# A change to a kernel

A Trainium2 kernel in raw Bass. Each change is traced through the code before it is run; then its result is given, and at the end why.

## The inputs

From the reference program:

~~~python
kernel_name = 'mk_gnn_ffn_d2_gnn_r8_e70db1'
~~~

The reference program's inputs, by name, type and shape:

~~~text
x: float32 [6250, 256]
src: int32 [206250]
dst: int32 [206250]
edge_type_500: int32 [206250]
L0_gnn_W1: float32 [256, 256]
L0_gnn_W2: float32 [256, 256]
L0_gnn_b: float32 [256]
L0_ffn_weight: float32 [256, 256]
L0_ffn_bias: float32 [256]
L1_gnn_relation_emb: float32 [500, 256]
L1_gnn_msg_w: float32 [4, 64, 64]
L1_gnn_msg_b: float32 [4, 64]
L1_gnn_upd_w: float32 [4, 64, 64]
L1_gnn_upd_b: float32 [4, 64]
L1_gnn_gate_w: float32 [1, 256]
L1_gnn_gate_b: float32 [1]
L1_ffn_attention_mask: float32 [8, 1, 1, 512]
L1_ffn_wr: float32 [256, 1]
L1_ffn_br: float32 [1]
L1_ffn_w1: float32 [256, 1024]
L1_ffn_b1: float32 [1024]
L1_ffn_w2: float32 [1024, 256]
L1_ffn_b2: float32 [256]
~~~

## The kernel

This version passes the check below. Parts that the changes do not touch are left out, as marked.

~~~python
import concourse.bass as bass
from concourse import mybir
from contextlib import ExitStack
F32 = mybir.dt.float32
BF16 = mybir.dt.bfloat16
F16 = mybir.dt.float16
I32 = mybir.dt.int32
ALU = mybir.AluOpType
ACT = mybir.ActivationFunctionType
AX = mybir.AxisListType.X
P = 128
N = 6250
D = 256
E = 206250
R = 500
H = 1024
NB = -(-N // P)
TAIL = N - (NB - 1) * P
W = 260
DW = D + 1
C = 35
WIN = C * P
SLOTS = NB * C
GRAN = 15
NP = 125
PER = E // NP
GROUPS = PER // GRAN
RG = 18
SG = 7
SPB = C // SG
EV = (C + 1) // 2
OD = C // 2
GR = 6
QG = EV // GR
RK = 4
RP = R // RK
EPB = 2 * QG
OPB = -(-OD // 2)
HT = H // P
HG = 30
HN = PER // HG
TC = -(-SLOTS // P)
TOP = N // 2 - 1
CB = -(-TOP // P)
CTAIL = TOP - (CB - 1) * P
FI = CB // 2 + 1
OUT_OF_REACH = 1 << 13
DIGITS = 10
TRIALS = 7
COUNTS = DIGITS + 3
EPS = 1e-5
UT = E // NP
SK = 3
U = 7
G = 8
class Chain:
    def __init__(self, eng, sem):
        self.eng, self.sem, self.base, self.n = eng, sem, 0, 0
    def __call__(self, ins):
        self.n += 1
        ins.then_inc(self.sem, 1)
        self.eng.wait_ge(self.sem, self.base + self.n)
    def enter(self, step, per):
        self.start, self.per = (self.base, self.n), per
        self.base, self.n = self.start[0] + self.start[1] + step * per, 0
    def leave(self, steps):
        assert self.n == self.per, (self.n, self.per)
        self.base, self.n = self.start[0] + self.start[1] + steps * self.per, 0
def program(nc, x, src, dst, etype, w1_0, w2_0, b_0, wf, bf, rel, msg_w, msg_b, upd_w, upd_b,
            gate_w, gate_b, wr, br, w1, b1, w2, b2, out):
    ctx = ExitStack()
    with ctx:
        def sb(name, shape, dt=F32):
            return ctx.enter_context(nc.sbuf_tensor(name, shape, dt))
        def sem(name):
            return ctx.enter_context(nc.semaphore(name))
        t1_d = nc.dram_tensor("t1_d", (NB * P, W), F32).ap()
        t2_d = nc.dram_tensor("t2_d", (NB * P, W), F32).ap()
        types_d = nc.dram_tensor("types_d", (SLOTS, P), F16).ap()
        rel_d = nc.dram_tensor("rel_d", (NB * QG, P, GR * DW), F32).ap()
        relw_d = nc.dram_tensor("relw_d", (R, DW), F32).ap()
        acc_d = nc.dram_tensor("acc_d", (NB * P, W), F32).ap()
        h_d = nc.dram_tensor("h_d", (NB * P, W), F32).ap()
        X = sb("X", [P, NB, D])
        accf = sb("accf", [P, NB * W])
        work = sb("work", [P, RG * W + 2 * GR * DW + GR * P + RK * GR * P])
        srci = sb("srci", [P, SLOTS], I32)
        dstf = sb("dstf", [P, SLOTS])
        both = sb("both", [P, 4 * 2 * D])
        sel = both[:, 0:2 * SG * P].rearrange("p (h j e) -> p h j e", h=2, e=P)
        zst = both[:, 0:4 * D].rearrange("p (r d) -> p r d", r=2)
        zts = both[:, 4 * D:8 * D].rearrange("p (r d) -> p r d", r=2)
        acc = accf[:, :].rearrange("p (b w) -> p b w", w=W)
        gath = work[:, 0:RG * W].rearrange("p (k w) -> p k w", w=W)
        o = RG * W
        relg = work[:, o:o + 2 * GR * DW].rearrange("p (h j w) -> p h j w", h=2, w=DW)
        types_h = work[:, o:o + TC * P // 2].bitcast(F16).rearrange("p (c e) -> p c e", e=P)
        o += 2 * GR * DW
        types_w = work[:, o:o + GR * P].bitcast(F16).rearrange("p (h n) -> p h n", h=2)
        types = types_w[:, :, :].rearrange("p h (j e) -> p h j e", e=P)
        o += GR * P
        oht = work[:, o:o + RK * GR * P].bitcast(BF16).rearrange("p (h t j e) -> p h t j e", h=2, t=RK, e=P)
        u_rows, u_rel, u_old = gath[0:NP, 0, :], gath[0:NP, 1, :], gath[0:NP, 2, :]
        u_edge = gath[0:NP, 3, :].bitcast(I32)[:, P:P + 3]
        u_dst = gath[0:NP, 3, :].bitcast(I32)[:, 0:NP]
        u_dstf, u_own = gath[0:NP, 4, 0:NP], gath[0:NP, 4, P:P + 1]
        src_n = work[0:NP, 0:PER].bitcast(I32)
        o = PER
        dst_n = work[0:NP, o:o + PER + 1].bitcast(I32)
        o += PER + 2
        hhi = work[0:NP, o:o + PER // 2].bitcast(BF16)
        o += PER // 2
        hlo = work[0:NP, o:o + PER // 2].bitcast(BF16)
        o += PER // 2
        ohlo = work[0:NP, o:o + HG * P].bitcast(BF16).rearrange("p (r l t) -> p r l t", r=2, l=P)
# ... lines 116 to 126 left out
        typf = accf[:, o + SLOTS:o + 2 * SLOTS]
        descent = dstf[0:NP, 0:PER]
        rel_sb = sel[:, :, :, :].rearrange("p h j e -> p (h j e)")[:, 0:RK * DW].rearrange("p (k w) -> p k w", w=DW)
        dsti = dstf[:, :].bitcast(I32)
        o = 2 * H
        f1 = work[:, 0:o].rearrange("p (t n) -> p t n", t=2)
        f2 = work[:, o:o + HT * D].rearrange("p (t n) -> p t n", t=HT)
        o += HT * D
        hid = work[:, o:o + 2 * HT * 2 * P].rearrange("p (r t n) -> p r t n", r=2, t=HT)
        o = 2 * H + HT * D
        place_lo = work[:, o:o + NB * P // 2].bitcast(BF16).rearrange("p (b l) -> p b l", l=P)
        o += NB * P // 2
        place_w = work[:, o:o + NB * CB].bitcast(BF16).rearrange("p (b q h) -> p b q h", q=2, h=CB)
        o += NB * CB
        place_hi = work[:, o:o + NB * CB // 2 + 1].bitcast(BF16)[:, 0:NB * CB].rearrange("p (b h) -> p b h", h=CB)
        hg = accf[:, 0:CB * W].rearrange("p (c w) -> p c w", w=W)
        base = X[:, 0:CB, :]
        relb = sb("relb", [P, 3, RK, DW + 1], BF16)
        tid = sb("tid", [P, RK])
        gw = sb("gw", [P, D])
        gprod = sb("gprod", [P, 2, D])
        gb = sb("gb", [P, 1])
        glog = sb("glog", [P, RK])
        ident = sb("ident", [P, P])
        ones = sb("ones", [P, P])
        iof = sb("iof", [P, P])
        iob = sb("iob", [P, P], BF16)
        zb = sb("zb", [P, P], BF16)
        w1s = sb("w1s", [P, 2, D])
        w2s = sb("w2s", [P, 2, D])
# ... lines 157 to 213 left out
        psE = ctx.enter_context(nc.psum_tensor("psE", [P, 4, 512], F32))
        psT = ctx.enter_context(nc.psum_tensor("psT", [P, 2, 512], F32))
        psY = ctx.enter_context(nc.psum_tensor("psY", [P, 2, 512], F32))
        psR = [psT[:, 0, :], psT[:, 1, :], psY[:, 0, :], psY[:, 1, :]]
# ... lines 218 to 255 left out
        s_pe = sem("s_pe")
# ... lines 257 to 303 left out
        s_rl = [sem(f"s_rl{h}") for h in range(2)]
# ... lines 305 to 311 left out
        def steps(eng, step):
            first = 3
            turns = (NB - first) // G
            for j in range(first):
                step(j, j % 2)
            with eng.Fori(0, turns) as i:
                for k in range(G):
                    step(first + G * i + k, (first + k) % 2)
            for j in range(first + G * turns, NB + 3):
                step(j, j % 2)
        def there(j):
            return not isinstance(j, int) or 0 <= j < NB
        block = ctx.enter_context(nc.Block())
        def loads(layer, b, k):
            r = k % RG
            per = 2 if r + RG < C else 1
            return (layer * NB + b) * per + k // RG + 1
        def group(layer, b, q):
            return (layer * NB + b) * QG + q
        def members(layer, q):
            return min(GR, (OD if layer else EV) - GR * q)
        def relations(layer, b, j):
            return layer * NB * EV + (OD if layer else EV) * b + j + 1
        half = RG // 2
        pairs = [list(range(j, min(j + 2, end))) for lo, end in ((0, half), (half, OD)) for j in range(lo, end, 2)]
        pair_of = {j: i for i, p in enumerate(pairs) for j in p}
        def bank(layer, b, j):
            return (j + j // half + 2 * (b % 2)) % 4 if layer else (EV * b + j) % 4
        @block.sync
        def _(sp):
# ... lines 342 to 345 left out
            sp.dma_start(dst_n[0:NP - 1, PER:PER + 1], dst.rearrange("(p e) -> p e", e=PER)[1:NP, 0:1],
                         allow_slow_non_contiguous=True).then_inc(s_dst, 16)
            sp.dma_start(rel_sb[0:RP, :, 0:D], rel.rearrange("(k p) d -> p k d", k=RK)).then_inc(s_gw, 16)
            sp.dma_start(gw[:, :], gate_w.broadcast_to([P, D])).then_inc(s_gw, 16)
            sp.dma_start(gb[:, :], gate_b.rearrange("(o d) -> o d", o=1).broadcast_to([P, 1])).then_inc(s_gw, 16)
            sp.dma_start(X[:, 0:NB - 1, :], x[0:(NB - 1) * P, :].rearrange("(b p) d -> p b d", p=P)).then_inc(s_x, 16)
            sp.dma_start(X[0:TAIL, NB - 1, :], x[(NB - 1) * P:N, :]).then_inc(s_x, 16)
            sp.wait_ge(s_relw, 1)
            sp.dma_start(relw_d.rearrange("(k p) d -> p k d", k=RK), rel_sb[0:RP, :, :]).then_inc(s_relwd, 16)
            sp.wait_ge(s_tp, 1)
            for c in range(NB // U):
# ... lines 357 to 367 left out
            def table(layer, dram):
                for c in range(NB // 7):
                    sp.wait_ge(s_trow, layer * NB + 7 * (c + 1))
                    sp.dma_start(dram.rearrange("(b p) w -> p b w", p=P)[:, 7 * c:7 * c + 7, :],
                                 acc[:, 7 * c:7 * c + 7, :]).then_inc(s_td, 16)
            def load_types(layer, b, q):
                g, n = group(layer, b, q), members(layer, q)
                row = layer * NB * EV + (OD if layer else EV) * b + GR * q
                if g >= 2:
                    sp.wait_ge(s_oht, g - 1)
                sp.dma_start(types_w[0:RP, g % 2, 0:n * P], types_d[row:row + n, :].rearrange(
                    "(o s) e -> o (s e)", o=1).broadcast_to([RP, n * P])).then_inc(s_tb[g % 2], 16)
            def store_rows(b, q):
                g = group(0, b, q)
                sp.wait_ge(s_relc, GR * (g + 1))
                sp.dma_start(rel_d[g, :, :], relg[:, g % 2, :, :].rearrange("p j w -> p (j w)")).then_inc(s_rst[g % 2], 16)
            def load_rows(b, q):
                g = group(0, b, q)
                if g >= 2:
                    sp.wait_ge(s_pe, 2 * (g - 1))
                sp.dma_start(relg[:, g % 2, :, :].rearrange("p j w -> p (j w)"), rel_d[g, :, :]).then_inc(s_rl[g % 2], 16)
            def unordered(layer):
                sp.load(any_drop, unsorted[0:1, 0:1])
                with sp.If_ne(any_drop, 0):
                    sp.wait_ge(s_uzero, layer + 1)
                    sp.dma_start(acc_d.rearrange("(b p) w -> p b w", p=P), acc[:, :, :]).then_inc(s_uacc, 16)
                    sp.wait_ge(s_uacc, 32 * layer + 16)
                    with sp.Fori(0, UT // SK) as i:
                        for k in range(SK):
                            e0 = (SK * i + k) * NP
                            for n, a in enumerate((src, dst, etype)):
                                sp.dma_start(u_edge[:, n:n + 1], a[bass.ds(e0, NP)].rearrange("(e o) -> e o", o=1),
                                             allow_slow_non_contiguous=True).then_inc(s_uload[k], 16)
                            sp.dma_start(u_dst, dst[bass.ds(e0, NP)].rearrange("(o e) -> o e", o=1).broadcast_to(
                                [NP, NP])).then_inc(s_uload[k], 16)
                            sp.wait_ge(s_uput[k], 16 * (layer * (UT // SK) + i) + 16)
                            sp.sem_inc(s_utile, 1)
                    sp.dma_start(acc[:, :, :], acc_d.rearrange("(b p) w -> p b w", p=P)).then_inc(s_uacc, 16)
                    sp.wait_ge(s_uacc, 32 * layer + 32)
# ... lines 407 to 419 left out
            load_types(1, 0, 1)
            sp.wait_ge(s_rst[0], 16 * (NB * QG - NB * QG // 2))
            sp.wait_ge(s_rst[1], 16 * (NB * QG // 2))
            load_rows(0, 0)
            load_rows(0, 1)
# ... lines 425 to 432 left out
            sp.wait_ge(s_mm, 2 * SLOTS)
            sp.wait_ge(s_oht, 2 * NB * QG)
            sp.dma_start(f1, w1.rearrange("(t p) n -> p t n", p=P)).then_inc(s_fw, 16)
            sp.dma_start(f2, w2.rearrange("(t p) n -> p t n", p=P)).then_inc(s_fw, 16)
# ... lines 437 to 443 left out
            sp.wait_ge(s_out, 16 * (NB // 7 + 1))
            sp.wait_ge(s_put, 16 * CB)
        @block.gpsimd
        def _(pool):
# ... lines 448 to 452 left out
            pool.memset(zb[:, :], 0.0).then_inc(s_const, 1)
            pool.iota(counted, [[1, P], [0, HG]], base=0, channel_multiplier=0, allow_small_or_imprecise_dtypes=True).then_inc(s_const, 1)
            pool.memset(tri[:, :], 1.0).then_inc(s_pool, 1)
            pool.iota(valid[:, :], [[P, NB]], base=0, channel_multiplier=1, allow_small_or_imprecise_dtypes=True).then_inc(s_const, 1)
            pool.iota(shift[:, :], [[-3, DIGITS]], base=3 * (DIGITS - 1), channel_multiplier=0).then_inc(s_const, 1)
            pool.iota(digit[:, :], [[1, TRIALS]], base=1, channel_multiplier=0).then_inc(s_const, 1)
            pool.iota(tid[:, :], [[RP, RK]], base=0, channel_multiplier=1, allow_small_or_imprecise_dtypes=True).then_inc(s_const, 1)
            pool.wait_ge(s_pool, 2)
            pool.affine_select(out=tri[:, :], in_=tri[:, :], compare_op=ALU.is_gt, fill=0.0, base=0,
# ... lines 462 to 464 left out
            def gathers(layer, table):
                for b in range(NB):
                    for k in range(C):
                        if k >= RG:
                            pool.wait_ge(s_mm, layer * SLOTS + C * b + k - RG + 1)
                        elif b > 0:
                            last = k + RG if k + RG < C else k
                            pool.wait_ge(s_mm, layer * SLOTS + C * (b - 1) + last + 1)
                        n = C * b + k
                        pool.indirect_dma_start(gath[:, k % RG, :], None, table, bass.IndirectOffsetOnAxis(
                            ap=srci[:, n:n + 1], axis=0)).then_inc(s_g[k % RG], 16)
            any_drop = pool.alloc_register("any_drop_pool")
            def unordered(layer, table):
                pool.load(any_drop, unsorted[0:1, 0:1])
                with pool.If_ne(any_drop, 0):
                    with pool.Fori(0, UT // SK) as i:
                        for k in range(SK):
                            n = layer * (UT // SK) + i
                            pool.wait_ge(s_uload[k], 64 * n + 64)
                            pool.sem_inc(s_turn, 1)
                            pool.wait_ge(s_td, 16 * (NB // 7) * (1 + layer))
                            pool.indirect_dma_start(u_rows, None, table, bass.IndirectOffsetOnAxis(
                                ap=u_edge[:, 0:1], axis=0)).then_inc(s_urows[k], 16)
                            if layer == 1:
                                pool.wait_ge(s_relwd, 16)
                                pool.indirect_dma_start(u_rel[:, 0:DW], None, relw_d, bass.IndirectOffsetOnAxis(
                                    ap=u_edge[:, 2:3], axis=0)).then_inc(s_urows[k], 16)
                            pool.wait_ge(s_uto, layer * UT + SK * i + k + 1)
                            pool.sem_inc(s_turn, 1)
                            pool.wait_ge(s_uacc, 32 * layer + 16)
                            pool.indirect_dma_start(u_old, None, acc_d, bass.IndirectOffsetOnAxis(
                                ap=u_edge[:, 1:2], axis=0)).then_inc(s_uold[k], 16)
                            pool.wait_ge(s_uadd, layer * UT + SK * i + k + 1)
                            pool.sem_inc(s_turn, 1)
                            pool.wait_ge(s_uacc, 32 * layer + 16)
                            pool.indirect_dma_start(acc_d, bass.IndirectOffsetOnAxis(ap=u_edge[:, 1:2], axis=0),
                                                    u_old, None).then_inc(s_uput[k], 16)
# ... lines 502 to 526 left out
            for k in range(4):
                pool.wait_ge(s_base[k], 16 * -(-(CB - k) // 4))
            for c in range(CB):
                rows = P if c < CB - 1 else CTAIL
                pool.wait_ge(s_fo, c + 3)
                pool.indirect_dma_start(out, bass.IndirectOffsetOnAxis(ap=picked[0:rows, c:c + 1], axis=0),
                                        base[0:rows, c, :], None).then_inc(s_put, 16)
        @block.tensor
        def _(pe):
# ... lines 536 to 543 left out
            pe.wait_ge(s_cnt, 1)
            nc.tensor.matmul(psY[:, 1, 0:NB + 2], ones[0:NP, :], cnt[0:NP, :], start=True, stop=True).then_inc(s_lo, 1)
            for n in range(HN):
                pe.wait_ge(s_oh, n + 1)
# ... lines 548 to 553 left out
            for c in range(TC):
# ... lines 555 to 557 left out
                pe.wait_ge(s_sc, c + 1)
                nc.tensor.transpose(psT[0:w, c % 2, 0:P], typf[:, P * c:P * c + w], ident[:, :]).then_inc(s_st, 1)
            pe.wait_ge(s_kneg, 1)
            for m in range(3):
# ... lines 562 to 566 left out
            def relation(layer, b, j):
                g = group(layer, b, j // GR)
                if j % GR == 0:
                    pe.wait_ge(s_oht, g + 1)
                if layer == 0:
                    if EV * b + j >= 4:
                        pe.wait_ge(s_relc, EV * b + j - 3)
                elif held[bank(1, b, j)]:
                    pe.wait_ge(s_po, held[bank(1, b, j)])
                if layer == 1:
                    held[bank(1, b, j)] = OPB * b + pair_of[j] + 1
                for t in range(RK):
                    for part in range(3):
                        ins = nc.tensor.matmul(psR[bank(layer, b, j)][:, 0:DW], oht[0:RP, g % 2, t, j % GR, :],
                                               relb[0:RP, part, t, 0:DW], start=(t == part == 0),
                                               stop=(t == RK - 1 and part == 2))
                ins.then_inc(s_rel, 1)
            def aggregate(layer, b, k):
                if k == 0 and b >= 2:
                    pe.wait_ge(s_ev, layer * NB + b - 1)
                if k % SG == 0:
                    pe.wait_ge(s_sel, (layer * NB + b) * SPB + k // SG + 1)
                if layer == 0:
                    pe.wait_ge(s_g[k % RG], 16 * loads(0, b, k))
                elif k % 2 == 0:
                    pe.wait_ge(s_pe, EPB * b + k // 6 + 1)
                else:
                    pe.wait_ge(s_po, OPB * b + pair_of[k // 2] + 1)
                half = ((layer * NB + b) * SPB + k // SG) % 2
                nc.tensor.matmul(psE[:, b % 2, 0:DW], sel[:, half, k % SG, :], gath[:, k % RG, 0:DW],
                                 start=(k == 0), stop=(k == C - 1)).then_inc(s_mm, 1)
            held = [0] * 4
            def edge_pass(layer):
                if layer == 1:
                    for j in range(3):
                        relation(1, 0, j)
                for b in range(NB):
                    for k in range(C):
                        if layer == 1 and k % 2:
                            j = k // 2 + 3
                            if j < OD:
                                relation(1, b, j)
                            elif b + 1 < NB:
                                relation(1, b + 1, j - OD)
                        aggregate(layer, b, k)
                        if layer == 0 and k % 2 == 0:
                            relation(0, b, k // 2)
            any_drop = pe.alloc_register("any_drop_pe")
            def unordered(layer):
                pe.load(any_drop, unsorted[0:1, 0:1])
                with pe.If_ne(any_drop, 0):
                    with pe.Fori(0, UT // SK) as i:
                        for k in range(SK):
                            n = layer * UT + SK * i + k
                            pe.wait_ge(s_usel, n + 1)
                            if layer == 0:
                                pe.wait_ge(s_urows[k], 16 * i + 16)
                            else:
                                pe.wait_ge(s_uprod, SK * i + k + 1)
                            nc.tensor.matmul(psE[0:NP, 0, 0:DW], sel[0:NP, 0, 0, 0:NP], u_rows[:, 0:DW],
                                             start=True, stop=True).then_inc(s_umm, 1)
            def dense(stage, nk, weights):
                first = stage * NB
                def turn(n, par, gap=1):
                    pe.wait_ge(s_z, n + 3)
                    pe.wait_ge(s_zts, n + gap)
                    for t in range(nk):
                        ins = nc.tensor.transpose(psT[:, par, t * P:t * P + P], zst[:, par, t * P:t * P + P], ident[:, :])
                    ins.then_inc(s_ztp, 1)
                def product(n, par, gap=1):
                    pe.wait_ge(s_zts, n + 3)
                    pe.wait_ge(s_yo, n + gap)
                    for t in range(nk):
                        ins = nc.tensor.matmul(psY[:, par, 0:D], zts[:, par, t * P:t * P + P], weights(t),
                                               start=(t == 0), stop=(t == nk - 1))
                    ins.then_inc(s_y, 1)
# ... lines 643 to 668 left out
            def turn_m(j, r, gap=1):
                pe.wait_ge(s_z, base_m + j + 3)
                pe.wait_ge(s_zts, base_m + j + gap)
                for t in range(2):
                    ins = nc.tensor.transpose(psT[:, r, t * P:t * P + P], zst[:, r, t * P:t * P + P], ident[:, :])
                ins.then_inc(s_ztp, 1)
            def messages_and_update(j, r):
                if there(j + 1):
                    turn_m(j + 1, 1 - r)
                if there(j):
                    pe.wait_ge(s_zts, base_m + j + 3)
                    pe.wait_ge(s_yo, base_m + j + (2 if isinstance(j, int) and j == 0 else 1))
                    for t in range(2):
                        ins = nc.tensor.matmul(psY[:, r, 0:D], zts[:, r, t * P:t * P + P], wt[:, 1, t, :],
# ... lines 683 to 700 left out
            with pe.Fori(0, COUNTS) as i:
                pe.wait_ge(s_hits, i + 1)
                nc.tensor.matmul(psE[:, 0, 0:TRIALS], ones[:, :], hits[:, :], start=True, stop=True).then_inc(s_total, 1)
            for n, marks in enumerate((tie, pick)):
                pe.wait_ge(s_hits, COUNTS + 1 + n)
                nc.tensor.matmul(psE[:, 1, 0:NB], tri[:, :], marks[:, :], start=True, stop=True)
                nc.tensor.matmul(psE[:, 2, 0:NB], ones[:, :], marks[:, :], start=True, stop=True).then_inc(s_total, 1)
            pe.wait_ge(s_place, 1)
            for b in range(NB):
# ... lines 710 to 713 left out
            def turn(m, par, blocks=2):
                pe.wait_ge(s_fz, m + 3)
                pe.wait_ge(s_fts, m + 1)
                for t in range(2):
                    for q in range(blocks):
                        ins = nc.tensor.transpose(psT[:, par, (2 * t + q) * P:(2 * t + q) * P + P],
                                                  zst[:, par, q * D + t * P:q * D + t * P + P], ident[:, :])
                ins.then_inc(s_ftp, 1)
            def feed(m, par, blocks=2):
                w = blocks * P
                pe.wait_ge(s_fts, m + 3)
                for ht in range(HT):
                    pe.wait_ge(s_hs, HT * m + ht + 1)
                    for t in range(2):
                        ins = nc.tensor.matmul(psE[:, ht % 4, 0:w], f1[:, t, ht * P:ht * P + P],
                                               zts[:, par, 2 * t * P:2 * t * P + w], start=(t == 0), stop=(t == 1))
                    ins.then_inc(s_hp, 1)
                for q in range(blocks):
                    pe.wait_ge(s_fc, 2 * m + q + 1)
                    for ht in range(HT):
                        pe.wait_ge(s_hs, HT * m + ht + 5)
                        ins = nc.tensor.matmul(psY[:, q, 0:D], hid[:, par, ht, q * P:q * P + P], f2[:, ht, :],
                                               start=(ht == 0), stop=(ht == HT - 1))
# ... lines 737 to 750 left out
        def _(act):
# ... lines 752 to 773 left out
            act.wait_ge(s_sq, 1)
            nc.scalar.activation(glog[0:RP, :], glog[0:RP, :], ACT.Sigmoid, bias=gb[0:RP, :]).then_inc(s_sqd, 1)
            act.wait_ge(s_sq, 2)
            nc.scalar.activation(degu[:, :], degu[:, :], ACT.Sqrt).then_inc(s_sqd, 1)
# ... lines 778 to 785 left out
            def block_out(layer, b):
                act.wait_ge(s_mm, layer * SLOTS + C * b + C)
                nc.scalar.copy(acc[:, b, 0:DW], psE[:, b % 2, 0:DW]).then_inc(s_ev, 1)
            def edge_pass(layer):
                act.wait_ge(s_td, (layer + 1) * 16 * (NB // 7))
                for b in range(NB):
                    for j in range(EV if layer == 0 else 0):
                        g = group(0, b, j // GR)
                        act.wait_ge(s_rel, relations(0, b, j))
                        if j % GR == 0 and g >= 2:
                            act.wait_ge(s_rst[g % 2], 16 * (g // 2))
                        nc.scalar.copy(relg[:, g % 2, j % GR, :], psR[bank(0, b, j)][:, 0:DW]).then_inc(s_relc, 1)
                        if j == 2 and b > 0:
                            block_out(0, b - 1)
                    if layer == 1:
                        block_out(1, b)
                if layer == 0:
                    block_out(0, NB - 1)
            def squares(b):
                act.wait_ge(s_ssq, b + 1)
                act.wait_ge(s_emb, b + 1)
                nc.scalar.activation(sqj[:, :], acc[:, b, 0:D], ACT.Square,
                                     accum_out=ssq[:, bass.ds(b, 1)]).then_inc(s_ssq, 1)
            def dense(stage, nk):
                def copy(n, par, gap=1):
                    act.wait_ge(s_ztp, n + 3)
                    act.wait_ge(s_y, n + gap)
                    nc.scalar.copy(zts[:, par, 0:nk * P], psT[:, par, 0:nk * P]).then_inc(s_zts, 1)
# ... lines 814 to 840 left out
            def rows_m(j, r):
                act.wait_ge(s_ztp, base_m + j + 1)
                nc.scalar.copy(zst[:, r, 0:D], acc[:, j, 0:D]).then_inc(s_z, 1)
            def turned_m(j, r, gap=1):
                act.wait_ge(s_ztp, base_m + j + 3)
                act.wait_ge(s_y, base_m + j + gap)
                nc.scalar.copy(zts[:, r, 0:D], psT[:, r, 0:D]).then_inc(s_zts, 1)
            def messages_and_update(j, r):
                if there(j + 2):
                    rows_m(j + 2, r)
                if there(j + 1):
                    turned_m(j + 1, 1 - r)
                if there(j - 1):
                    act.wait_ge(s_uztp, j + 2)
                    act.wait_ge(s_uy, j)
                    nc.scalar.copy(zts[:, 1 - r, D:2 * D], psE[:, 1 - r, 0:D]).then_inc(s_uzts, 1)
# ... lines 857 to 863 left out
            def feed(m, par, blocks=2):
                w = blocks * P
                for ht in range(HT):
                    act.wait_ge(s_hp, HT * m + ht + 1)
                    nc.scalar.activation(hid[:, par, ht, 0:w], psE[:, ht % 4, 0:w], ACT.Gelu_apprx_tanh,
                                         bias=b1s[:, ht:ht + 1]).then_inc(s_hs, 1)
# ... lines 870 to 874 left out
        def _(dve):
            v = nc.vector
            link = Chain(dve, s_dve)
            roots = [0]
            def root(t, ahead):
                roots[0] += 1
                ahead.then_inc(s_sq, 1)
                dve.wait_ge(s_sqd, roots[0])
                link(v.reciprocal(t, t))
            dve.sem_inc(s_z, 2)
            dve.sem_inc(s_uz, 2)
            dve.sem_inc(s_uyo, 2)
            dve.sem_inc(s_yo, 2)
            dve.sem_inc(s_fz, 2)
            dve.sem_inc(s_fts, 2)
            dve.sem_inc(s_fo, 2)
            dve.sem_inc(s_fc, 2)
            v.memset(X[:, NB - 1, :], 0.0)
            v.memset(dst_n[:, PER:PER + 1], 1 << 13).then_inc(s_pad, 1)
            def moments():
                link(v.tensor_tensor(sm0[:, :], st[:, :, 1], st[:, :, 4], ALU.add))
                link(v.tensor_scalar(mean[:, :], sm0[:, :], 0.5, None, ALU.mult))
                link(v.tensor_tensor(sm0[:, :], st[:, :, 1], st[:, :, 4], ALU.subtract))
                link(v.tensor_tensor(sm0[:, :], sm0[:, :], sm0[:, :], ALU.mult))
                link(v.tensor_tensor(sm1[:, :], st[:, :, 2], st[:, :, 5], ALU.add))
                link(v.tensor_scalar(sm1[:, :], sm1[:, :], 1.0 / D, EPS, ALU.mult, ALU.add))
                root(rstd[:, :], v.scalar_tensor_tensor(rstd[:, :], sm0[:, :], 0.25, sm1[:, :], ALU.mult, ALU.add))
            def normed(out, b):
                return v.tensor_scalar(out, X[:, b, :], mean[:, bass.ds(b, 1)], rstd[:, bass.ds(b, 1)],
                                       ALU.subtract, ALU.mult)
            dve.wait_ge(s_const, 12)
            link(v.tensor_scalar(starts[:, 0:NB], iof[:, 0:NB], float(P), None, ALU.mult))
# ... lines 907 to 944 left out
            for n in range(HN):
                if n >= 2:
                    dve.wait_ge(s_hmm, n - 1)
                for one_hot, bits, wide in ((ohlo, hlo, P), (ohhi, hhi, NB)):
                    ins = v.tensor_tensor(one_hot[:, n % 2, :, :],
                                          bits[:, HG * n:HG * n + HG].unsqueeze(1).broadcast_to([NP, wide, HG]),
                                          counted[:, 0:wide, :], ALU.is_equal)
                ins.then_inc(s_oh, 1)
            dve.wait_ge(s_edst, 16 * NB)
            v.tensor_tensor(dstf[:, :].rearrange("p (b k) -> p b k", k=C), dsti.rearrange("p (b k) -> p b k", k=C),
                            b128[:, :].unsqueeze(2).broadcast_to([P, NB, C]), ALU.subtract)
            dve.wait_ge(s_etyp, 16 * NB)
            t_in = typi.rearrange("p (b k) -> p b k", k=C)
            v.tensor_copy(typf[:, 0:NB * EV].rearrange("p (b j) -> p b j", j=EV), t_in[:, :, 0:C:2])
            v.tensor_copy(typf[:, NB * EV:SLOTS].rearrange("p (b j) -> p b j", j=OD), t_in[:, :, 1:C:2]).then_inc(s_cv, 1)
            dve.wait_ge(s_relwd, 16)
            for part in range(3):
                link(v.tensor_copy(relb[0:q, part, :, 0:DW], rel_sb[0:q, :, :]))
                if part < 2:
                    link(v.tensor_tensor(rel_sb[0:q, :, :], rel_sb[0:q, :, :], relb[0:q, part, :, 0:DW], ALU.subtract))
            dve.wait_ge(s_hist, 1)
            root(degu[:, :], v.tensor_scalar(degu[:, :], psY[:, 0, 0:NB], 1.0, None, ALU.max))
            dve.wait_ge(s_w, 16 * (3 + 32 + 8))
            for m in (1, 2):
                for bo, bi in ((0, 3), (1, 2), (2, 3)):
                    p0 = 64 * (bo % 2)
                    a = wraw[p0:p0 + 64, m, bo // 2, 64 * bi:64 * bi + 64]
                    ins = v.tensor_scalar(a, a, -1.0, None, ALU.mult)
            ins.then_inc(s_kneg, 1)
            dve.wait_ge(s_x, 32)
            with dve.Fori(0, NB // U) as i:
                for k in range(U):
# ... lines 977 to 986 left out
            for b in range(NB):
                v.tensor_scalar(acc[:, b, 0:D], X[:, b, :], mean[:, b:b + 1], rdeg[:, b:b + 1],
                                ALU.subtract, ALU.mult).then_inc(s_trow, 1)
            def pick_edges(layer, b, g):
                n = (layer * NB + b) * SPB + g
                if n >= 2:
                    dve.wait_ge(s_mm, SG * (n - 1))
                k = C * b + SG * g
                v.tensor_tensor(sel[:, n % 2, :, :], iof[:, :].unsqueeze(1).broadcast_to([P, SG, P]),
                                dstf[:, k:k + SG].unsqueeze(2).broadcast_to([P, SG, P]), ALU.is_equal).then_inc(s_sel, 1)
            def one_hots(layer, b, q):
                g, n = group(layer, b, q), members(layer, q)
                dve.wait_ge(s_tb[g % 2], 16 * (g // 2 + 1))
                if g >= 2:
                    before = g - 2
                    lb, bb, qb = before // (NB * QG), before % (NB * QG) // QG, before % QG
                    dve.wait_ge(s_rel, relations(lb, bb, GR * qb + members(lb, qb) - 1))
                for t in range(RK):
                    ins = v.tensor_scalar(oht[0:RP, g % 2, t, 0:n, :], types[0:RP, g % 2, 0:n, :], tid[0:RP, t:t + 1],
                                          None, ALU.is_equal)
                ins.then_inc(s_oht, 1)
            def even_products(b, e):
                g = group(0, b, e // 2)
                for i in range(3):
                    k = 6 * e + 2 * i
                    dve.wait_ge(s_g[k % RG], 16 * loads(1, b, k))
                if e % 2 == 0:
                    dve.wait_ge(s_rl[g % 2], 16 * (g // 2 + 1))
                r = 6 * e % RG
                rows = gath[:, r:r + 5:2, 0:DW]
                j = 3 * (e % 2)
                v.tensor_tensor(rows, rows, relg[:, g % 2, j:j + 3, :], ALU.mult).then_inc(s_pe, 1)
            def odd_products(b, o):
                j, n = pairs[o][0], len(pairs[o])
                dve.wait_ge(s_rel, relations(1, b, j + n - 1))
                for i in range(n):
                    k = 2 * (j + i) + 1
                    dve.wait_ge(s_g[k % RG], 16 * loads(1, b, k))
                first = bank(1, b, j)
                pair = (psT if first < 2 else psY)[:, first % 2:first % 2 + n, 0:DW]
                k0 = (2 * j + 1) % RG
                rows = gath[:, k0:k0 + 2 * n - 1:2, 0:DW]
                v.tensor_tensor(rows, rows, pair, ALU.mult).then_inc(s_po, 1)
            def edge_pass(layer):
                pick_edges(layer, 0, 0)
                one_hots(layer, 0, 0)
                if layer == 1:
                    even_products(0, 0)
                    odd_products(0, 0)
                for b in range(NB):
                    for k in range(C):
                        ahead, slot = (b, k + 5) if k + 5 < C else (b + 1, k + 5 - C)
                        if ahead < NB and slot % SG == 0:
                            pick_edges(layer, ahead, slot // SG)
                        ahead, slot = (b, k + 9) if k + 9 < C else (b + 1, k + 9 - C)
                        if ahead < NB and slot % 12 == 0 and slot // 12 < QG:
                            one_hots(layer, ahead, slot // 12)
                        if layer == 1:
                            ahead, slot = (b, k + 2) if k + 2 < C else (b + 1, k + 2 - C)
                            if ahead < NB and slot % 6 == 0:
                                even_products(ahead, slot // 6)
                            ahead, slot = (b, k + 2) if k + 2 < C else (b + 1, k + 2 - C)
                            if ahead < NB and slot % 2 and slot // 2 == pairs[pair_of[slot // 2]][0]:
                                odd_products(ahead, pair_of[slot // 2])
            any_drop = dve.alloc_register("any_drop_dve")
            def unordered(layer):
                dve.load(any_drop, unsorted[0:1, 0:1])
                with dve.If_ne(any_drop, 0):
                    v.memset(accf[:, :], 0.0).then_inc(s_uzero, 1)
                    with dve.Fori(0, UT // SK) as i:
                        for k in range(SK):
                            n = layer * UT + SK * i + k
                            dve.wait_ge(s_uload[k], 64 * (layer * (UT // SK) + i) + 64)
                            v.tensor_copy(u_dstf, u_dst)
                            v.tensor_copy(u_own, u_edge[:, 1:2]).then_inc(s_uown, 1)
                            dve.wait_ge(s_uown, n + 1)
                            dve.sem_inc(s_uto, 1)
                            v.tensor_scalar(sel[0:NP, 0, 0, 0:NP], u_dstf, u_own, None, ALU.is_equal).then_inc(s_usel, 1)
                            if layer == 1:
                                dve.wait_ge(s_urows[k], 16 * (UT // SK) + 32 * i + 32)
                                v.tensor_tensor(u_rows[:, 0:DW], u_rows[:, 0:DW], u_rel[:, 0:DW],
                                                ALU.mult).then_inc(s_uprod, 1)
                            dve.wait_ge(s_uold[k], 16 * (layer * (UT // SK) + i) + 16)
                            dve.wait_ge(s_umm, n + 1)
                            v.tensor_tensor(u_old[:, 0:DW], u_old[:, 0:DW], psE[0:NP, 0, 0:DW], ALU.add).then_inc(s_uadd, 1)
                    dve.wait_ge(s_uacc, 32 * layer + 32)
            edge_pass(0)
# ... lines 1074 to 1076 left out
            root(inq[:, :], v.tensor_scalar(inq[:, :], acc[:, :, D], 1.0, None, ALU.max))
            def sweep(stage, rows, step, after=None):
                dve.wait_ge(s_ztp, stage * NB + 2)
                rows(0, 0)
# ... lines 1081 to 1092 left out
            def freed(stage, j):
                dve.wait_ge(s_ztp, stage * NB + j + 1)
            def product(stage, j):
                dve.wait_ge(s_y, stage * NB + j + 3)
            def taken(stage, j):
                dve.wait_ge(s_yo, stage * NB + j + 3)
            def settle():
                link(v.memset(glog[:, 0:1], 0.0))
            def rows0(j, r):
                deg_j = degu[:, bass.ds(j, 1)]
                v.scalar_tensor_tensor(zst[:, r, 0:D], acc[:, j, 0:D], deg_j, tmp[:, r, :], ALU.mult, ALU.add)
                v.scalar_tensor_tensor(zst[:, r, D:2 * D], acc[:, j, 0:D], deg_j, tmp[:, r, :],
                                       ALU.mult, ALU.mult).then_inc(s_z, 1)
            def step0(j, r, first=False, left=G):
                if left > 1:
                    freed(0, j + 2)
                    rows0(j + 2, r)
                if left > 2:
                    normed(tmp[:, 1 - r, :], j + 3)
                product(0, j)
                v.scalar_tensor_tensor(gprod[:, r, :], psY[:, r, 0:D], has[:, bass.ds(j, 1)], b0s[:, :],
                                       ALU.mult, ALU.add).then_inc(s_yo, 1)
                taken(0, j)
                v.scalar_tensor_tensor(acc[:, j, 0:D], gprod[:, r, :], 0.01, gprod[:, r, :],
                                       ALU.mult, ALU.max).then_inc(s_emb, 1)
# ... lines 1118 to 1140 left out
            def rows1(j, r):
                normed(zst[:, r, 0:D], j).then_inc(s_z, 1)
            def moments_of(j):
                v.bn_stats(st[:, j, :], X[:, j, :])
            def step1(j, r, first=False, left=G):
                if left > 1:
                    freed(1, j + 2)
                    rows1(j + 2, r)
                product(1, j)
                v.tensor_tensor(gprod[:, r, :], psY[:, r, 0:D], bfs[:, :], ALU.add).then_inc(s_yo, 1)
                taken(1, j)
                v.tensor_tensor(X[:, j, :], X[:, j, :], gprod[:, r, :], ALU.add)
                if not first:
                    moments_of(j - 1)
# ... lines 1155 to 1161 left out
            for b in range(NB):
                v.tensor_scalar(acc[:, b, 0:D], X[:, b, :], mean[:, b:b + 1], rdeg[:, b:b + 1],
                                ALU.subtract, ALU.mult).then_inc(s_trow, 1)
            edge_pass(1)
            dve.wait_ge(s_ev, 2 * NB)
# ... lines 1167 to 1273 left out
            link(v.tensor_scalar(sm0[:, 0:CB], psE[:, 3, CB:2 * CB], float(P), None, ALU.mult))
            v.tensor_tensor(picked[:, :], sm0[:, 0:CB], psE[:, 3, 0:CB], ALU.add).then_inc(s_picked, 1)
            def rows(m, r, i, blocks=2):
                for q in range(blocks):
                    dve.wait_ge(s_h[2 * r + q], 16 * i + 16)
                dve.wait_ge(s_ftp, m + 1)
                v.tensor_copy(zst[:, r, 0:blocks * D].rearrange("p (q d) -> p q d", d=D),
                              hg[:, bass.ds(2 * m, blocks), 0:D]).then_inc(s_fz, 1)
            def turned(m, r, blocks=2):
                dve.wait_ge(s_ftp, m + 3)
                dve.wait_ge(s_fy, 2 * m + 1)
                w = blocks * P
                v.tensor_copy(zts[:, r, :].rearrange("p (t n) -> p t n", t=2)[:, :, 0:w],
                              psT[:, r, :].rearrange("p (t n) -> p t n", t=2)[:, :, 0:w]).then_inc(s_fts, 1)
            def finish(m, r, i, blocks=2):
                for q in range(blocks):
                    dve.wait_ge(s_base[2 * r + q], 16 * i + 16)
                    dve.wait_ge(s_fy, 2 * m + q + 3)
                    v.tensor_tensor(gprod[:, q, :], psY[:, q, 0:D], b2s[:, :], ALU.add).then_inc(s_fc, 1)
                    c = 2 * m + q
                    dve.wait_ge(s_fc, c + 3)
                    v.scalar_tensor_tensor(base[:, c, :], gprod[:, q, :], hg[:, c, D:DW], base[:, c, :],
                                           ALU.mult, ALU.add).then_inc(s_fo, 1)
                dve.wait_ge(s_fo, 2 * m + blocks + 2)
# ... lines 1298 to 1313 left out
_INS = ['x', 'src', 'dst', 'edge_type_500', 'L0_gnn_W1', 'L0_gnn_W2', 'L0_gnn_b', 'L0_ffn_weight', 'L0_ffn_bias',
        'L1_gnn_relation_emb', 'L1_gnn_msg_w', 'L1_gnn_msg_b', 'L1_gnn_upd_w', 'L1_gnn_upd_b', 'L1_gnn_gate_w',
        'L1_gnn_gate_b', 'L1_ffn_wr', 'L1_ffn_br', 'L1_ffn_w1', 'L1_ffn_b1', 'L1_ffn_w2', 'L1_ffn_b2']
def kernel(**inputs):
# ... lines 1318 to 1322 left out
    for name in _INS:
        a = _np.ascontiguousarray(inputs[name])
        arrays[f"in_{name}"] = a
        args.append(nc.dram_tensor(f"in_{name}", a.shape, mybir.dt.from_np(a.dtype), kind="ExternalInput").ap())
    args.append(nc.dram_tensor("out_0", (N, D), F32, kind="ExternalOutput").ap())
# ... lines 1328 to 1331 left out
~~~

## The check

Each version is built for the chip and then run in the instruction-level simulator with its race detector on. The run must end, and the outputs must be finite and agree with the reference within bounds. A version can fail by a data race, a semaphore race, a deadlock, NaN or inf, wrong values, a read of memory that it has not written, or a refusal by the build. The simulator fills memory that was never written with NaN and refuses most reads of bytes that still belong to an earlier tile.

## Change 1, to the kernel above

~~~diff
--- before.py
+++ after.py
@@ -5,6 +5,7 @@
 BF16 = mybir.dt.bfloat16
 F16 = mybir.dt.float16
 I32 = mybir.dt.int32
+F32R = mybir.dt.float32r
 ALU = mybir.AluOpType
 ACT = mybir.ActivationFunctionType
 AX = mybir.AxisListType.X
@@ -30,14 +31,14 @@
 SPB = C // SG
 EV = (C + 1) // 2
 OD = C // 2
-GR = 6
+GR = 3
 QG = EV // GR
 RK = 4
 RP = R // RK
-EPB = 2 * QG
+EPB = QG
 OPB = -(-OD // 2)
 HT = H // P
-HG = 30
+HG = 15
 HN = PER // HG
 TC = -(-SLOTS // P)
 TOP = N // 2 - 1
@@ -83,7 +84,8 @@
         h_d = nc.dram_tensor("h_d", (NB * P, W), F32).ap()
         X = sb("X", [P, NB, D])
         accf = sb("accf", [P, NB * W])
-        work = sb("work", [P, RG * W + 2 * GR * DW + GR * P + RK * GR * P])
+        work = sb("work", [P, 2 * H + HT * D + 2 * HT * 2 * P])
+        oht = sb("oht", [P, 2, RK, GR, P], F32R)
         srci = sb("srci", [P, SLOTS], I32)
         dstf = sb("dstf", [P, SLOTS])
         both = sb("both", [P, 4 * 2 * D])
@@ -98,8 +100,6 @@
         o += 2 * GR * DW
         types_w = work[:, o:o + GR * P].bitcast(F16).rearrange("p (h n) -> p h n", h=2)
         types = types_w[:, :, :].rearrange("p h (j e) -> p h j e", e=P)
-        o += GR * P
-        oht = work[:, o:o + RK * GR * P].bitcast(BF16).rearrange("p (h t j e) -> p h t j e", h=2, t=RK, e=P)
         u_rows, u_rel, u_old = gath[0:NP, 0, :], gath[0:NP, 1, :], gath[0:NP, 2, :]
         u_edge = gath[0:NP, 3, :].bitcast(I32)[:, P:P + 3]
         u_dst = gath[0:NP, 3, :].bitcast(I32)[:, 0:NP]
@@ -136,12 +136,11 @@
         o = 2 * H + HT * D
         place_lo = work[:, o:o + NB * P // 2].bitcast(BF16).rearrange("p (b l) -> p b l", l=P)
         o += NB * P // 2
-        place_w = work[:, o:o + NB * CB].bitcast(BF16).rearrange("p (b q h) -> p b q h", q=2, h=CB)
-        o += NB * CB
-        place_hi = work[:, o:o + NB * CB // 2 + 1].bitcast(BF16)[:, 0:NB * CB].rearrange("p (b h) -> p b h", h=CB)
+        place_w = dstf[:, 0:NB * CB].bitcast(BF16).rearrange("p (b q h) -> p b q h", q=2, h=CB)
+        place_hi = srci[:, 0:NB * CB // 2 + 1].bitcast(BF16)[:, 0:NB * CB].rearrange("p (b h) -> p b h", h=CB)
         hg = accf[:, 0:CB * W].rearrange("p (c w) -> p c w", w=W)
         base = X[:, 0:CB, :]
-        relb = sb("relb", [P, 3, RK, DW + 1], BF16)
+        relb = sb("relb", [P, 2, RK, DW + 1], F32R)
         tid = sb("tid", [P, RK])
         gw = sb("gw", [P, D])
         gprod = sb("gprod", [P, 2, D])
@@ -384,7 +383,7 @@
             def load_rows(b, q):
                 g = group(0, b, q)
                 if g >= 2:
-                    sp.wait_ge(s_pe, 2 * (g - 1))
+                    sp.wait_ge(s_pe, g - 1)
                 sp.dma_start(relg[:, g % 2, :, :].rearrange("p j w -> p (j w)"), rel_d[g, :, :]).then_inc(s_rl[g % 2], 16)
             def unordered(layer):
                 sp.load(any_drop, unsorted[0:1, 0:1])
@@ -576,10 +575,10 @@
                 if layer == 1:
                     held[bank(1, b, j)] = OPB * b + pair_of[j] + 1
                 for t in range(RK):
-                    for part in range(3):
-                        ins = nc.tensor.matmul(psR[bank(layer, b, j)][:, 0:DW], oht[0:RP, g % 2, t, j % GR, :],
-                                               relb[0:RP, part, t, 0:DW], start=(t == part == 0),
-                                               stop=(t == RK - 1 and part == 2))
+                    for part in range(2):
+                        ins = nc.tensor.matmul(psR[bank(layer, b, j)][:, 0:DW + 1], oht[0:RP, g % 2, t, j % GR, :],
+                                               relb[0:RP, part, t, :], start=(t == part == 0),
+                                               stop=(t == RK - 1 and part == 1))
                 ins.then_inc(s_rel, 1)
             def aggregate(layer, b, k):
                 if k == 0 and b >= 2:
@@ -589,7 +588,7 @@
                 if layer == 0:
                     pe.wait_ge(s_g[k % RG], 16 * loads(0, b, k))
                 elif k % 2 == 0:
-                    pe.wait_ge(s_pe, EPB * b + k // 6 + 1)
+                    pe.wait_ge(s_pe, EPB * b + k // (2 * GR) + 1)
                 else:
                     pe.wait_ge(s_po, OPB * b + pair_of[k // 2] + 1)
                 half = ((layer * NB + b) * SPB + k // SG) % 2
@@ -890,6 +889,8 @@
             dve.sem_inc(s_fo, 2)
             dve.sem_inc(s_fc, 2)
             v.memset(X[:, NB - 1, :], 0.0)
+            v.memset(oht[:, :, :, :, :].bitcast(F32), 0.0)
+            v.memset(relb[:, :, :, :].bitcast(F32), 0.0)
             v.memset(dst_n[:, PER:PER + 1], 1 << 13).then_inc(s_pad, 1)
             def moments():
                 link(v.tensor_tensor(sm0[:, :], st[:, :, 1], st[:, :, 4], ALU.add))
@@ -958,10 +959,9 @@
             v.tensor_copy(typf[:, 0:NB * EV].rearrange("p (b j) -> p b j", j=EV), t_in[:, :, 0:C:2])
             v.tensor_copy(typf[:, NB * EV:SLOTS].rearrange("p (b j) -> p b j", j=OD), t_in[:, :, 1:C:2]).then_inc(s_cv, 1)
             dve.wait_ge(s_relwd, 16)
-            for part in range(3):
-                link(v.tensor_copy(relb[0:q, part, :, 0:DW], rel_sb[0:q, :, :]))
-                if part < 2:
-                    link(v.tensor_tensor(rel_sb[0:q, :, :], rel_sb[0:q, :, :], relb[0:q, part, :, 0:DW], ALU.subtract))
+            link(v.tensor_copy(relb[0:q, 0, :, 0:DW], rel_sb[0:q, :, :]))
+            link(v.tensor_tensor(rel_sb[0:q, :, :], rel_sb[0:q, :, :], relb[0:q, 0, :, 0:DW].bitcast(F32), ALU.subtract))
+            link(v.tensor_copy(relb[0:q, 1, :, 0:DW], rel_sb[0:q, :, :]))
             dve.wait_ge(s_hist, 1)
             root(degu[:, :], v.tensor_scalar(degu[:, :], psY[:, 0, 0:NB], 1.0, None, ALU.max))
             dve.wait_ge(s_w, 16 * (3 + 32 + 8))
@@ -1006,16 +1006,14 @@
                                           None, ALU.is_equal)
                 ins.then_inc(s_oht, 1)
             def even_products(b, e):
-                g = group(0, b, e // 2)
-                for i in range(3):
+                g = group(0, b, e)
+                for i in range(GR):
                     k = 6 * e + 2 * i
                     dve.wait_ge(s_g[k % RG], 16 * loads(1, b, k))
-                if e % 2 == 0:
-                    dve.wait_ge(s_rl[g % 2], 16 * (g // 2 + 1))
+                dve.wait_ge(s_rl[g % 2], 16 * (g // 2 + 1))
                 r = 6 * e % RG
                 rows = gath[:, r:r + 5:2, 0:DW]
-                j = 3 * (e % 2)
-                v.tensor_tensor(rows, rows, relg[:, g % 2, j:j + 3, :], ALU.mult).then_inc(s_pe, 1)
+                v.tensor_tensor(rows, rows, relg[:, g % 2, :, :], ALU.mult).then_inc(s_pe, 1)
             def odd_products(b, o):
                 j, n = pairs[o][0], len(pairs[o])
                 dve.wait_ge(s_rel, relations(1, b, j + n - 1))
@@ -1039,8 +1037,8 @@
                         if ahead < NB and slot % SG == 0:
                             pick_edges(layer, ahead, slot // SG)
                         ahead, slot = (b, k + 9) if k + 9 < C else (b + 1, k + 9 - C)
-                        if ahead < NB and slot % 12 == 0 and slot // 12 < QG:
-                            one_hots(layer, ahead, slot // 12)
+                        if ahead < NB and slot % 6 == 0 and slot // 6 < QG:
+                            one_hots(layer, ahead, slot // 6)
                         if layer == 1:
                             ahead, slot = (b, k + 2) if k + 2 < C else (b + 1, k + 2 - C)
                             if ahead < NB and slot % 6 == 0:
~~~

### Trace

1. The diff in order, as alterations only.
 - `F32R` is added.
 - `GR` goes 6 to 3, so `QG` = 18 // 3 = 6. `EPB` becomes `QG`. `HG` goes 30 to 15.
 - `work` is resized, and `oht` becomes its own `F32R` buffer.
 - `place_w` and `place_hi` move from `work` to `dstf` and `srci`.
 - `relb` becomes two `F32R` parts.
 - The `load_rows` wait becomes `s_pe` >= `g - 1`.
 - `relation` runs 2 parts over `DW + 1` = 258 columns, and `aggregate` indexes `s_pe` by `k // 6`.
 - Memsets of `oht` and `relb` are added, and the split of `rel_sb` is rewritten.
 - `even_products` takes one group per call.
 - The `one_hots` trigger goes from every 12 slots to every 6.

2. Does everything still fit in `work`?
 - It has 2048 + 2048 + 4096 = 8192 words.
 - `gath` ends at 4680, `relg` at 4680 + 1542 = 6222, `types_w` at 6606, and `types_h` at 4680 + 896 = 5576.
 - In the histogram, `hlo` ends at 4952 and `ohlo` at 6872. An `ohhi` of 15 * 49 = 735 words would end at 7607, though its line is left out.
 - `place_lo` ends at 4096 + 3136 = 7232, and `hid` ends at 8192.
 - All of these stay inside. The net SBUF change of these tensors is about -13648 + 12288 + 2064 = +704 bytes. The total cannot be formed from the printed lines.

3. Can `place_w` in `dstf` and `place_hi` in `srci` hit live data?
 - `CB` = 25, so 1225 words of 1715 are used, and 613 words of 1715.
 - The last reader of `dstf` is `pick_edges`, and the last reader of `srci` is the pool gathers.
 - DVE passes `dve.wait_ge(s_ev, 2 * NB)` first. That implies all layer 1 matmuls, and so all gathers.
 - The lines that write the placement are left out; nothing printed conflicts.

4. Are the new operands sound?
 - 258 columns fit the 512-column bank.
 - Column 257 of `relb` is read and never copied, but the memset `v.memset(relb[:, :, :, :].bitcast(F32), 0.0)` writes it. That memset precedes every `s_oht` increment on DVE, whose queue the Trainium skill's PSUM page calls strict FIFO.
 - The residual goes through `link` on both sides, so its reads are ordered.
 - The Trainium skill does not say what further rules `float32r` operands carry. No printed line contradicts them.

5. Do the even products line up?
 - `even_products(b, e)` now covers j = 3e..3e+2, slots k = 6e, 6e+2, 6e+4, with `relg` half `g % 2`.
 - One `s_pe` increment per group gives 6 per block, which equals `EPB`.
 - `aggregate(1, b, 34)` waits 6b + 5 + 1, the last of the block.
 - `load_rows(g)` waits `g - 1`, which is the product of group g-2. This closes.

6. Is every `one_hots` call still issued?
 - The prologue of `edge_pass` is unchanged: `one_hots(layer, 0, 0)`. The loop looks ahead by 9 with `slot % 6 == 0 and slot // 6 < QG`.
 - In block 0: k = 0 gives slot 9, k = 3 gives slot 12 (group 2), k = 9 gives slot 18 (group 3), k = 15 gives 24, and k = 21 gives 30 (group 5).
 - Then k = 26 gives slot 0 of block 1, and k = 32 gives slot 6 of block 1.
 - Slot 6 of block 0 would need k = -3. Before the change the first in-loop slot was 12, at k = 3, so nothing was lost.
 - Now `one_hots(layer, 0, 1)` is never emitted, in either layer. Blocks 1 to 48 get all six groups.

7. What do the `s_oht` counts do in layer 0?
 - After `one_hots(0,0,0)` the count is 1. Group 2 then waits `s_rel` >= 3. PE gives that at k = 4, with `pick_edges` slot 7 already issued at k = 2, so the count becomes 2.
 - PE's `relation(0, 0, 3)` has g = 1 and waits `s_oht` >= 2. Group 2's increment meets it.
 - It therefore multiplies by `oht[:, 1]`, which still holds the memset zeros. Relations 3, 4 and 5 come out zero.
 - Group 3 waits `s_rel` >= 6, which is met, and the count becomes 3. From there each relation group g waits for the increment of group g + 1.
 - Middle trip: g = 100 waits 101, which `one_hots` of group 101 supplies. Of PE's relations, that call needs only group 99's. It keeps moving.

8. What happens at the end of layer 0?
 - Layer 0 should give 49 * 6 = 294 increments and gives 293. The last, group 293, is issued at k = 21 of block 48.
 - PE at k = 30 of block 48 runs `relation(0, 48, 15)`, with g = 288 + 5 = 293. It waits `s_oht` >= 294.
 - The next increment is `one_hots(1, 0, 0)`, which opens `edge_pass(1)` on DVE. That lies behind `root(inq[:, :], ...)`, which reads `acc`, and behind the sweeps of layer 0, which wait for PE transposes (`s_ztp`).
 - PE is stuck in program order before those transposes, and aggregates 31 to 34 of block 48 do not run. ACT waits on `s_rel`, so `block_out(0, 48)` never runs either.
 - Lines 1074 to 1076 are left out. Yet `sweep` itself opens with `dve.wait_ge(s_ztp, stage * NB + 2)`, whose later values only PE supplies. PE and DVE wait on each other.

9. Is there an earlier fault from the same gap?
 - `load_types` for group 3 rewrites `types_w` half 1 after `s_oht` >= 2. The missing call was the one that waited `s_tb[1]` >= 16 for group 1's load.
 - Those two DMAs write the same bytes. The Trainium skill's DMA page says DMAs on one queue are not ordered in completion.
 - In practice group 2's load, issued between them, has landed by then. This is a possible exposure that a detector may or may not report, depending on how it treats one queue.

10. Weighing. The hang follows on every schedule, because 294 is waited for and 293 increments can come. The zero relations in block 0 would give wrong values, but the run would not reach its end. The pair of type loads, if unordered, would come earlier in time and is the main rival, a data race. The forecast is a deadlock at the last relation group of layer 0.

Verdict before the run: it deadlocks (chance of passing: 3 in 100).

### Result

The version deadlocked.

~~~text
DeadlockException: Deadlock detected!
simulate(): machine quiescent with 5 timeline(s) still parked — deadlock:
  Core 0: ACT waits for PE, PE waits for DVE, DVE waits for ACT.
  The program has branches, so an instruction said to be still to come may never run.
  Core 0: ACT is stuck at I-45885 (EventSemaphore, just before kernel.py:796): s_rel (Sem131) is 879 and must be >= 880. PE I-30859 (Matmult, kernel.py:579) would add 1, but comes 8 instructions after I-30851, where PE is stuck; 835 more instructions would add to it.
  Core 0: PE is stuck at I-30851 (EventSemaphore, just before kernel.py:579): s_oht (Sem130) is 293 and must be >= 294. DVE I-50541 (TensorScalarPtr, kernel.py:1005) would add 1, but comes 390 instructions after I-49487, where DVE is stuck; 292 more instructions would add to it.
  Core 0: DVE is stuck at I-49487 (TensorLoad, kernel.py:1051): s_ev (Sem137) is 48 and must be >= 49. ACT I-45892 (TensorCopy, kernel.py:787) would add 1, but comes 4 instructions after I-45885, where ACT is stuck; 49 more instructions would add to it.
  Core 0: PL is stuck at I-9878 (RegisterMove, just before kernel.py:473): s_td (Sem134) is 112 and must be >= 224. SP I-1672 (DMACopy, kernel.py:370) would add 16, but comes 34 instructions after I-1605, where SP is stuck; 6 more instructions would add to it.
  Core 0: SP is stuck at I-1605 (DMACopy, kernel.py:382): s_relc (Sem132) is 879 and must be >= 882. ACT I-45886 (TensorCopy, kernel.py:796) would add 1, but comes 1 instruction after I-45885, where ACT is stuck; 2 more instructions would add to it.
~~~

## Trying a fix

Steps 6 to 8 found this fault: `one_hots(layer, 0, 1)` is never emitted, so `s_oht` stops at 293 where PE's `relation` for group 293 waits for 294. DVE, parked on `s_ev` at 48 of 49, cannot reach `edge_pass(1)`. The prologue must supply group 1 in both layers.

~~~diff
--- before.py
+++ after.py
@@ -1029,4 +1029,5 @@
                 pick_edges(layer, 0, 0)
                 one_hots(layer, 0, 0)
+                one_hots(layer, 0, 1)
                 if layer == 1:
                     even_products(0, 0)
~~~

Each layer now gives 294 `s_oht` increments in group order, 588 in all, which SP's later wait needs too. Group 1 waits only for `s_tb[1]`; group 295 also waits for group 293's relations, already complete. The `s_tb` wait again orders successive type loads. No space is added. Layer 1's even products, the `float32r` values and the moved placement buffers have not yet run to the end, and left-out lines may hide a fault there. Chance of passing: 87 in 100.

The patched version passed the check.

The run confirms that the missing group was the only fault the check meets: both layers and the later stages now complete. It ran in the simulator, not on a chip. The patch cures the fault and keeps the change whole; it only makes each prologue wait for a second type load. Changing the `k + 9` look-ahead to 6 in both layers would also reach slot 6, at k = 0, with less lead and untested.

## Why change 1 failed

The rule is the code's own: a wait for more increments than can arrive never ends. A fixed look-ahead of 9 in a loop reaches no slot below 9 of block 0, so the prologue must issue every group that starts there. Before the change the groups lay 12 slots apart, and the prologue's slot 0 was the only one below 9.

A chip would hang as well, since the missing increment is missing from the program itself (not run).

The trace in hindsight. The forecast was right. Step 6 decided it: running the look-ahead by hand showed that slot 6 "would need k = -3". Step 8's counts agree with the message.

One false statement stands in step 8: "PE and DVE wait on each other", by way of `s_ztp`. The message gives a ring of three, ACT on PE, PE on DVE, DVE on ACT, with DVE held at `s_ev`, before any sweep. That part rested on left-out lines.

Step 9's order, "issued between them", also rests on left-out calls. The run reported no race before the deadlock. The patched version restores the missing `s_tb[1]` wait, and it lacks step 7's zero relations.

To carry over. When a change shortens the spacing of work that a loop issues with a fixed look-ahead, list the first block's slots below the look-ahead distance at which work starts and check that the prologue issues each one, then compare total increments with the last wait.
